# A change to a kernel

A Trainium2 kernel in raw Bass. Each change is traced through the code before it is run; then its result is given, and at the end why.

## The inputs

The reference program's inputs, by name, type and shape:

~~~text
x: float32 [8, 128, 256]
ctx_2048: float32 [8, 128, 256]
mask_BxS2_bk0: bool [8, 128]
L0_attn_W_attn: float32 [256, 768]
L0_attn_W_proj: float32 [256, 256]
L0_attn_lambda_q1: float32 [256]
L0_attn_lambda_k1: float32 [256]
L0_attn_lambda_q2: float32 [256]
L0_attn_lambda_k2: float32 [256]
L0_xattn_W_fc: float32 [256, 256]
L0_xattn_b_fc: float32 [256]
L0_xattn_W_q: float32 [256, 256]
L0_xattn_b_q: float32 [256]
L0_xattn_W_k: float32 [256, 256]
L0_xattn_b_k: float32 [256]
L0_xattn_W_v: float32 [256, 256, 1, 1]
L0_xattn_b_v: float32 [256]
L0_ffn_ln1_w: float32 [256]
L0_ffn_ln2_w: float32 [256]
L0_ffn_kv_d_w: float32 [256, 64]
L0_ffn_q_d_w: float32 [256, 64]
L0_ffn_k_u_w: float32 [64, 128]
L0_ffn_v_u_w: float32 [64, 256]
L0_ffn_q_u_w: float32 [64, 128]
L0_ffn_rope_k_w: float32 [256, 128]
L0_ffn_rope_q_w: float32 [64, 128]
L0_ffn_o_w: float32 [256, 256]
L0_ffn_sh_gate: float32 [256, 128]
L0_ffn_sh_up: float32 [256, 128]
L0_ffn_sh_down: float32 [128, 256]
L0_ffn_r_gate: float32 [7, 256, 128]
L0_ffn_r_up: float32 [7, 256, 128]
L0_ffn_r_down: float32 [7, 128, 256]
L0_ffn_router_w: float32 [256, 7]
L0_ffn_router_b: float32 [7]
L1_attn_Wq: float32 [256, 256]
L1_attn_Wk: float32 [256, 256]
L1_attn_Wv: float32 [256, 256]
L1_attn_Wo: float32 [256, 256]
L1_attn_gamma: float32 [16]
L1_attn_beta: float32 [16]
L1_ffn_router_w: float32 [64, 256]
L1_ffn_gate_up_proj: float32 [64, 128, 256]
L1_ffn_down_proj: float32 [64, 256, 64]
L1_ffn_shared_gate_w: float32 [64, 256]
L1_ffn_shared_up_w: float32 [64, 256]
L1_ffn_shared_down_w: float32 [256, 64]
L1_ffn_shared_expert_gate_w: float32 [1, 256]
~~~

## The kernel

This version passes the check below. Parts that the changes do not touch are left out, as marked.

~~~python
from contextlib import ExitStack
import numpy as np
import concourse.bass as bass
from concourse import mybir
F32 = mybir.dt.float32
BF16 = mybir.dt.bfloat16
U8 = mybir.dt.uint8
ALU = mybir.AluOpType
ACT = mybir.ActivationFunctionType
AX_X = mybir.AxisListType.X
P = 128
NB = 8
D = 256
KC = D // P
NH = 16
HD = D // NH
EPS = 1e-5
# ... lines 18 to 34 left out
class Phase:
    total = {}
    def __init__(self, name, fires, turns=NB):
        self.name, self.fires = name, fires
        self.base = dict(Phase.total)
        for s, n in fires.items():
            Phase.total[s] = Phase.total.get(s, 0) + n * turns
def build(nc, t_in, out):
    Phase.total = {}
    common = {"xcur": 1, "xt_ps": 1, "xt_sb": 1}
    attn = dict(common, qk_ps=1, v_ps=1, va_sb=1, mv_sb=1, s_ps=2, o_ps=1, rec=1, o_sb=1,
                z_sb=1)
    norm = dict(bst=1, bag=1, bve=1, bpw=1, x_out=1)
    soft = dict(attn, mx=2, sub=2, exp=2, pt_ps=4, pt_a=2, pt_d=2)
    proj = dict(ot_ps=1, ot_sb=1, pr_ps=1)
    ATTN0 = Phase("attn0", dict(soft, **norm, qk_a=1, **proj))
    XATTN0 = Phase("xattn0", dict(soft, **norm, qk_a=1, rf_ps=1, rf_sb=1, rn_ps=1, xbv=1, x_ref=1))
    MLA0 = Phase("mla0", dict(soft, rms_v=1, rms_e=1, rms_p=1, xc0=1, lat_ps=1, lat_sb=1, rope_a=1, rope_b=1, raw_p=1,
# ... lines 53 to 66 stand in the diff
            return ctx.enter_context(nc.sbuf_tensor(name, shape, dt))
        def sem(name):
            return ctx.enter_context(nc.semaphore(name))
        X = sb("X", [P, NB, D])
        H = sb("H", [P, NB, D])
        CTX = sb("CTX", [P, NB, D])
        CTXT = sb("CTXT", [P, KC, NB, P])
        HT = sb("HT", [P, KC, NB, P])
        VA = sb("VA", [P, NB, NH, HD + 1])
        W = {n: sb(n, [P, c]) for n, c in WEIGHTS.items()}
        R = {n: sb("row_" + n, [P, c]) for n, c in ROWS.items()}
# ... lines 78 to 81 left out
        VALID = sb("VALID", [P, NB])
# ... lines 83 to 85 left out
        neghalf = sb("neghalf", [P, 32])
# ... lines 87 to 91 left out
        xT = sb("xT", [P, KC, P])
# ... lines 93 to 99 left out
        SM = sb("SM", [P, NH, P])
        PR = sb("PR", [P, NH, P])
        PT = sb("PT", [P, NH, P])
        mx = sb("mx", [P, NH])
        rec = sb("rec", [P, NH])
        O = sb("O", [P, D])
        OT = sb("OT", [P, KC, P])
        z = sb("z", [P, D])
        bst = sb("bst", [P, 6])
# ... lines 109 to 114 stand in the diff
        fms = sb("fms", [P, 4, 2 * NH])
        lg = sb("lg", [P, E1])
# ... lines 117 to 131 left out
        S = ctx.enter_context(nc.psum_tensor("S", [P, 2048], F32))
# ... lines 133 to 139 left out
        sems = {n: sem("s_" + n) for n in names}
# ... lines 141 to 146 left out
        s_gu, s_sil, s_h0, s_hid, s_dn = sem("s_gu"), sem("s_sil"), sem("s_h0"), sem("s_hid"), sem("s_dn")
        WGROUP = {"w0_qk": "a", "w0_v": "a", "w0_o": "a", "wx_fc": "b", "wx_q": "b", "wx_k": "b", "wx_v": "b",
# ... lines 149 to 158 stand in the diff
            eng.wait_ge(sems[s], v)
        s_apart = {"dve": sem("s_apart_dve"), "pool": sem("s_apart_pool")}
        def apart(eng, who):
            eng.sem_inc(s_apart[who], 1)
        def at(buf, i):
            return buf[:, i, :] if isinstance(i, int) else buf[:, bass.ds(i, 1), :]
# ... lines 165 to 173 left out
        MOES = {
# ... lines 175 to 182 left out
        def _(sp):
# ... lines 184 to 201 left out
            def moe(name, which):
                m = MOES[name]
                dr, u0, n_blocks = m["dram"], m["u0"], m["n"]
# ... lines 205 to 207 left out
                def load_b(n, slot):
# ... lines 209 to 211 left out
                    first = isinstance(n, int) and n == 0
# ... lines 213 to 217 left out
                if which == 1:
                    sp.wait_ge(s_dn, u0)
                load_w(0, 0)
                load_w(1, 1)
                with sp.Fori(0, NB) as i:
                    wait(sp, m["prev"], "cbt_sb", i, 1)
                    sp.dma_start(dr[:, bass.ds(i * P, P)], cbT[0:m["cols"], bass.ds(i, 1), :]).then_inc(s_cbd[which], 16)
                sp.wait_ge(s_cbd[which], 16 * NB)
                load_b(0, 0)
                load_b(1, 1)
                with sp.Fori(0, (n_blocks - 2) // 2) as j:
                    for k in range(2):
                        sp.wait_ge(s_dn, j * 4 + (u0 + 2 + 2 * k))
                        load_w(j * 2 + (2 + k), k)
                        load_b(j * 2 + (2 + k), k)
                if n_blocks % 2:
                    sp.wait_ge(s_dn, u0 + 2 * (n_blocks - 2))
                    load_w(n_blocks - 1, 0)
                    load_b(n_blocks - 1, 0)
# ... lines 237 to 268 stand in the diff
            pool.memset(VA[:, :, :, HD:HD + 1], 1.0).then_inc(s_pinit, 1)
            for j in range(9):
# ... lines 271 to 275 left out
            pool.wait_ge(s_cst, 16)
            pool.wait_ge(s_pinit, N_INIT)
# ... lines 278 to 288 stand in the diff
                if "rms_v" in ph.fires:
                    wait(pool, ph, "rms_v", i)
                    wait(pool, ph, "xcur", i)
                    pool.tensor_copy(xraw[:, :], at(src, i)).then_inc(sems["xc0"], 1)
                    power(ph, i, "rms_e", "rms_p", rms[:, 2:3], rms[:, 1:2])
                    wait(pool, ph, "rms_p", i, 1)
                    apart(pool, "pool")
# ... lines 296 to 301 stand in the diff
                        pool.tensor_copy(HT[:, :, i, :], xT[:, :, :]).then_inc(sems["ht"], 1)
                    else:
                        pool.tensor_copy(HT[:, :, bass.ds(i, 1), :], xT[:, :, :]).then_inc(sems["ht"], 1)
                    return
                if ph is XATTN1:
                    return
                if ph is XATTN0:
                    if isinstance(i, int) and i == 0:
# ... lines 310 to 312 left out
                    pool.tensor_tensor(at(X, i), at(X, i), R["bv"][:, :], ALU.add).then_inc(sems["xbv"], 1)
                if ph is MLA0:
                    wait(pool, ph, "rope_b", i, 1)
                    wait(pool, ph, "s_ps", i)
                    wait(pool, ph, "mv_sb", i)
                    pool.tensor_tensor(stat[:, :, :], rope1[:, 0:KC, :], rope2[:, 0:KC, :], ALU.add)
                    pool.tensor_tensor(raw[:, :, :], rope1[:, KC:2 * KC, :], rope2[:, KC:2 * KC, :], ALU.add).then_inc(sems["raw_p"], 1)
                    wait(pool, ph, "raw_p", i, 1)
                elif ph is ATTN1:
                    power(ph, i, "fm_e", "fm_p", fms[:, 3, :], fms[:, 2, :], 2 * NH)
                    return
                else:
                    wait(pool, ph, "qk_a", i, 1)
                masked(ph, i)
# ... lines 327 to 336 stand in the diff
                wait(pool, ph, "s_ps", i)
                pool.tensor_tensor(
                    mv[:, :, :, :],
# ... lines 340 to 360 stand in the diff
                if ph.name in XT_SCALE:
                    if ph is ROUTE0:
                        wait(act, ph, "ht", i)
                    for k in range(KC):
                        c_ = XT_SCALE[ph.name] + k
                        ins = act.activation(xT[:, k, :], src[:, k, :], ACT.Copy, scale=col(c_))
                    ins.then_inc(sems["xt_sb"], 1)
# ... lines 368 to 373 stand in the diff
                    wait(act, ph, "lg_sb", i, 1)
                    if ph is ROUTE0:
                        act.activation(ex[:, 0:E0], lg[:, 0:E0], ACT.Exp, scale=-1.0).then_inc(sems["lg_e"], 1)
                    else:
                        wait(act, ph, "r2", i, 1)
                        act.activation(ex[:, 0:64], lg[:, 0:64], ACT.Exp, bias=rsm[:, 0:1])
                        act.activation(ex[:, 64:65], lg[:, 64:65], ACT.Exp, scale=-1.0).then_inc(sems["lg_e"], 1)
                    return
                if ph is XATTN1:
# ... lines 383 to 391 left out
                if ph in (ATTN0, XATTN0):
                    wait(act, ph, "qk_ps", i, 1)
                    wait(act, ph, "mv_sb", i)
                    wait(act, ph, "s_ps", i)
                    if ph is ATTN0:
# ... lines 397 to 399 left out
                        act.activation(stat[:, :, :], t0[:, 0:KC, :], ACT.Copy, scale=qscale[:, 0:1]).then_inc(sems["qk_a"], 1)
                    else:
# ... lines 402 to 405 left out
                        ins.then_inc(sems["qk_a"], 1)
                if ph is ATTN1:
                    wait(act, ph, "fm_c", i, 1)
                    act.activation(fm2[:, :, :], fm1[:, :, :], ACT.Square).then_inc(sems["fm_q"], 1)
                wait(act, ph, "v_ps", i, 1)
                dst = VA[:, i, :, 0:HD] if isinstance(i, int) else VA[:, bass.ds(i, 1), :, 0:HD]
# ... lines 412 to 425 stand in the diff
                    wait(act, ph, "mv_sb", i)
# ... lines 427 to 432 stand in the diff
                    if ph is ATTN1:
                        wait(act, ph, "o_ps", i)
                        act.activation(PT[:, hs, :], SM[:, hs, :], ACT.Square, scale=0.25).then_inc(sems["exp"], 1)
                    else:
                        wait(act, ph, "pt_ps", i)
                        act.activation(PR[:, hs, :], SM[:, hs, :], ACT.Exp,
                                       scale=1.0 if ph is ATTN0 else 0.25).then_inc(sems["exp"], 1)
            def c(ph, i):
                if ph in (ROUTE0, ROUTE1):
                    n = E0 if ph is ROUTE0 else E1
                    wait(act, ph, "cbt_ps", i, 1)
                    dst = cbT[0:n, i, :] if isinstance(i, int) else cbT[0:n, bass.ds(i, 1), :]
                    act.activation(dst, OB[0:n, 0:P], ACT.Copy).then_inc(sems["cbt_sb"], 1)
                    return
                if ph is XATTN1:
                    wait(act, ph, "pt_ps", i, 1)
                    act.activation(PT[:, 0, :], T[0][:, 0:P], ACT.Copy).then_inc(sems["pt_a"], 1)
                    return
                if ph is ATTN1:
                    return
# ... lines 453 to 459 stand in the diff
            def experts(m, name):
                u0 = m["u0"]
                def unit(half, u):
                    act.wait_ge(s_gu, u + 1)
                    if not isinstance(u, int) or u >= 2:
                        act.wait_ge(s_h0, u - 1)
                    act.activation(sil[half][:, :], T[half][:, :], ACT.Silu).then_inc(s_sil, 1)
                unit(0, u0)
                unit(1, u0 + 1)
                with act.Fori(0, (m["n"] - 1) // 2) as j:
                    for k in range(4):
                        unit(k % 2, j * 4 + (u0 + 2 + k))
                if m["n"] % 2 == 0:
# ... lines 473 to 479 stand in the diff
            dve.tensor_copy(identb[:, :], ident).then_inc(s_init, 1)
            dve.tensor_copy(negb[:, :], CONST[:, C_NEG:C_NEG + P]).then_inc(s_init, 1)
            dve.wait_ge(s_row, 16 * len(ROWS))
            lr = R["lam"][:, :].rearrange("p (a n) -> p a n", a=4)
            for j in range(2):
                if j:
                    dve.wait_ge(s_lam, 1)
                dve.tensor_tensor_reduce(out=junk[:, :], in0=lr[:, 2 * j, :], in1=lr[:, 2 * j + 1, :], scale=1.0,
                                         scalar=0.0, op0=ALU.mult, op1=ALU.add,
                                         accum_out=lam[:, j:j + 1]).then_inc(s_lam, 1)
            dve.wait_ge(s_lame, 1)
            dve.tensor_tensor(lam[:, 4:5], lam[:, 2:3], lam[:, 3:4], ALU.subtract).then_inc(s_lam, 1)
            dve.wait_ge(s_lam, 3)
            c8 = float(8 ** -0.5)
            dve.tensor_scalar(lam[:, 5:6], lam[:, 4:5], 0.2, -c8, ALU.add, ALU.mult).then_inc(s_init, 1)
# ... lines 495 to 508 stand in the diff
                    dve.tensor_tensor(at(X, i), M[:, 0:D], at(X, i), ALU.add).then_inc(sems["x_ref"], 1)
                if ph is MLA0:
                    wait(dve, ph, "qk_ps", i, 1)
                    wait(dve, ph, "raw_p", i)
                    for s, tb, cc, dst in ((0, T[0], C_COS, rope1), (1, T[1], C_SIN, rope2)):
                        dve.tensor_tensor(dst[:, :, :], tb[:, :].rearrange("p (k t) -> p k t", t=P),
                                          CONST[:, cc:cc + P].unsqueeze(1).to_broadcast([P, 2 * KC, P]),
                                          ALU.mult).then_inc(sems["rope_a" if s == 0 else "rope_b"], 1)
                if ph is ATTN1:
                    feature_map(ph, i)
                if ph is ROUTE0:
                    route0(ph, i)
                if ph is ROUTE1:
                    route1(ph, i)
# ... lines 523 to 571 left out
                dve.tensor_copy(lg[:, :], M[:, 256:256 + E1]).then_inc(sems["lg_sb"], 1)
# ... lines 573 to 591 left out
            def b(ph, i):
                if ph in (ROUTE0, ROUTE1):
                    return
                if ph is XATTN1:
                    def row(m_):
                        return at(m_, i)
                    if isinstance(i, int) and i == 0:
                        dve.wait_ge(s_mk2, 1)
                    wait(dve, ph, "s_ps", i, 1)
                    wait(dve, ph, "exp", i)
                    dve.tensor_tensor(SM[:, 2, :], S[:, 0:P], row(MK), ALU.mult).then_inc(sems["mk_a"], 1)
                    wait(dve, ph, "mk_a", i, 1)
                    dve.tensor_tensor(SM[:, 3, :], SM[:, 2, :], row(MKN), ALU.add).then_inc(sems["mk_b"], 1)
                    wait(dve, ph, "mk_b", i, 1)
                    dve.tensor_reduce(mx[:, 0:1], SM[:, 3, :], AX_X, ALU.max).then_inc(sems["mxr"], 1)
                    wait(dve, ph, "mxr", i, 1)
                    dve.tensor_scalar(SM[:, 1, :], SM[:, 3, :], mx[:, 0:1], None, ALU.subtract).then_inc(sems["mx"], 1)
                    return
                for h in range(2):
                    hs = slice(8 * h, 8 * h + 8)
                    s_in = S[:, 1024 * h:1024 * h + 1024].rearrange("p (h t) -> p h t", h=8)
                    wait(dve, ph, "s_ps", i, h + 1)
                    if ph is ATTN1:
                        wait(dve, ph, "exp", i)
                        dve.tensor_tensor(SM[:, hs, :], s_in, tri.unsqueeze(1).to_broadcast([P, 8, P]),
                                          ALU.mult).then_inc(sems["sub"], 1)
                        continue
                    dve.tensor_reduce(mx[:, hs], s_in, AX_X, ALU.max).then_inc(sems["mx"], 1)
                    wait(dve, ph, "mx", i, h + 1)
                    wait(dve, ph, "exp", i)
                    dve.tensor_tensor(SM[:, hs, :], s_in, mx[:, hs].unsqueeze(2).to_broadcast([P, 8, P]),
                                      ALU.subtract).then_inc(sems["sub"], 1)
            def c(ph, i):
                if ph in (ROUTE0, ROUTE1, XATTN1):
                    return
                if ph is not ATTN1:
                    for q in (1, 3):
                        wait(dve, ph, "pt_ps", i, q + 1)
                        dve.tensor_copy(PT[:, 4 * q:4 * q + 4, :], T[1][:, :]).then_inc(sems["pt_d"], 1)
                ob = OB[:, 0:NH * (HD + 1)].rearrange("p (h d) -> p h d", h=NH)
                wait(dve, ph, "o_ps", i, 1)
                den = ob[:, :, HD:HD + 1]
                if ph is ATTN1:
                    dve.tensor_scalar(mx[:, :], den, EPS, None, ALU.add).then_inc(sems["ze"], 1)
                    wait(dve, ph, "ze", i, 1)
                    den = mx[:, :]
                dve.reciprocal(rec[:, :], den).then_inc(sems["rec"], 1)
                wait(dve, ph, "rec", i, 1)
                wait(dve, ph, "z_sb", i)
                dve.tensor_tensor(O[:, :].rearrange("p (h d) -> p h d", h=NH), ob[:, :, 0:HD],
                                  rec[:, :].unsqueeze(2).to_broadcast([P, NH, HD]), ALU.mult).then_inc(sems["o_sb"], 1)
            def layernorm(ph, i):
                wait(dve, ph, "z_sb", i, 1)
                dve.bn_stats(bst[:, :], z[:, :]).then_inc(sems["bst"], 1)
                wait(dve, ph, "bst", i, 1)
                apart(dve, "dve")
                dve.bn_aggr(bag[:, :], bst[:, :]).then_inc(sems["bag"], 1)
                wait(dve, ph, "bag", i, 1)
# ... lines 650 to 656 stand in the diff
                if ph is XATTN0:
                    wait(dve, ph, "o_sb", i, 1)
                    dve.tensor_tensor(z[:, :], O[:, :], at(X, i), ALU.add).then_inc(sems["z_sb"], 1)
                elif ph is XATTN1:
                    wait(dve, ph, "pr_ps", i, 1)
                    dve.reciprocal(rec[:, 1:2], rec[:, 0:1]).then_inc(sems["rec"], 1)
                    wait(dve, ph, "rec", i, 1)
                    v = VALID[:, i:i + 1] if isinstance(i, int) else VALID[:, bass.ds(i, 1)]
                    dve.tensor_tensor(rec[:, 2:3], rec[:, 1:2], v, ALU.mult).then_inc(sems["rv"], 1)
                    wait(dve, ph, "rv", i, 1)
                    dve.scalar_tensor_tensor(z[:, :], in0=OB[:, 0:D], scalar=rec[:, 2:3], in1=at(X, i),
                                             op0=ALU.mult, op1=ALU.add).then_inc(sems["z_sb"], 1)
                elif ph is ATTN0:
                    wait(dve, ph, "pr_ps", i, 1)
                    dve.scalar_tensor_tensor(z[:, :], in0=OB[:, 0:D], scalar=OUT0, in1=at(X, i),
                                             op0=ALU.mult, op1=ALU.add).then_inc(sems["z_sb"], 1)
                elif ph is MLA0:
                    wait(dve, ph, "pr_ps", i, 1)
                    dve.tensor_tensor(at(H, i), OB[:, 0:D], at(X, i), ALU.add).then_inc(sems["z_sb"], 1)
# ... lines 676 to 683 stand in the diff
                layernorm(ph, i)
            def experts(m, name):
                u0 = m["u0"]
                ub = [M, OB]
                def unit(half, u, slot, k):
                    dve.wait_ge(s_sil, u + 1)
                    if not isinstance(u, int) or u >= 2:
                        dve.wait_ge(s_hid, u - 1)
                        dve.wait_ge(s_dn, u - 1)
                    dve.scalar_tensor_tensor(hid0[half][:, :], in0=ub[half][:, :], scalar=m["scale"],
                                             in1=sil[half][:, :], op0=ALU.mult, op1=ALU.mult).then_inc(s_h0, 1)
                    dve.wait_ge(s_blk[slot], landed(dve, name, k))
                    dve.wait_ge(s_h0, u + 1)
                    dve.tensor_tensor(hid[half][:, :], hid0[half][:, :], wb[slot][:, 512 * half:512 * half + 512],
                                      ALU.mult).then_inc(s_hid, 1)
                unit(0, u0, 0, 1)
                unit(1, u0 + 1, 0, 1)
                with dve.Fori(0, (m["n"] - 1) // 2) as j:
                    for k in range(4):
                        slot = 1 - k // 2
                        unit(k % 2, j * 4 + (u0 + 2 + k), slot, j + (1 if slot else 2))
                if m["n"] % 2 == 0:
# ... lines 706 to 719 stand in the diff
            def mm(out_, lhsT, rhs, start=True, stop=True, **kw):
                return pe.matmul(out_, lhsT, rhs, start=start, stop=stop, **kw)
            def over_k(out_, lhsT, rhs):
# ... lines 723 to 738 stand in the diff
                if ph in (ROUTE0, ROUTE1):
                    n = E0 if ph is ROUTE0 else E1
                    w = wv("w_rt0" if ph is ROUTE0 else "w_rt1")
                    if first:
                        pe.wait_ge(s_w["d" if ph is ROUTE0 else "e"], NW["d" if ph is ROUTE0 else "e"])
# ... lines 744 to 749 stand in the diff
                        pe.wait_ge(s_w["a"], NW["a"])
                    w, v = wv("w0_qk"), wv("w0_v")
                    for c in range(4):
                        ins = over_k(t0[:, c, :], lambda k: w[:, k, c * P:c * P + P], lambda k: xT[:, k, :])
                    ins.then_inc(sems["qk_ps"], 1)
                if ph is XATTN0:
                    if first:
# ... lines 757 to 759 left out
                    cx = CTXT[:, :, i, :] if isinstance(i, int) else CTXT[:, :, bass.ds(i, 1), :]
                    if not first:
                        wait(pe, ph, "qk_a", i)
# ... lines 763 to 796 left out
                if ph is ATTN1:
                    if first:
                        pe.wait_ge(s_w["e"], NW["e"])
                    w, v = wv("w1_qk"), wv("w1_v")
# ... lines 801 to 821 stand in the diff
                        pe.wait_ge(s_init, 2)
                else:
# ... lines 824 to 831 stand in the diff
                        mm(bank, identb[:, :], negb[:, :].unsqueeze(1).to_broadcast([P, 4, P]), stop=False)
# ... lines 833 to 843 stand in the diff
                    wait(pe, ph, "exp", i, 1)
                    pe.transpose(T[0][:, 0:P], PR[:, 0, :], ident).then_inc(sems["pt_ps"], 1)
                    cx = CTX[:, i, :] if isinstance(i, int) else CTX[:, bass.ds(i, 1), :]
                    if isinstance(i, int):
                        pe.wait_ge(s_ctx, 16)
                    wait(pe, ph, "pt_a", i, 1)
                    wait(pe, ph, "z_sb", i)
                    if 1:
                        mm(OB[:, 0:D], PT[:, 0, :], cx).then_inc(sems["pr_ps"], 1)
                    return
                def pv(q):
                    if ph is ATTN1:
                        wait(pe, ph, "exp", i, q // 2 + 1)
# ... lines 857 to 863 left out
                wait(pe, ph, "z_sb", i)
                if ph is ATTN1:
                    wait(pe, ph, "va_sb", i, 1)
# ... lines 867 to 869 left out
                for q in range(4):
# ... lines 871 to 877 stand in the diff
                        ins = pe.transpose(T[q % 2][:, h * P:h * P + P], PR[:, 4 * q + h, :], ident)
                    ins.then_inc(sems["pt_ps"], 1)
                    if q >= 1:
                        if q == 1:
# ... lines 882 to 913 stand in the diff
            def experts(m, name):
                u0, n_blocks, prev = m["u0"], m["n"], m["prev"]
                ub = [M, OB]
                wait(pe, prev, "ht", NB)
                wait(pe, prev, "lg_sb", NB)
                wait(pe, prev, "cbt_sb", NB)
                wait(pe, m["ph"], "z_sb", 0)
                wait(pe, m["ph"], "sub", 0)
                wait(pe, m["ph"], "mk_a", 0)
# ... lines 923 to 943 left out
                with pe.Fori(0, (n_blocks - 1) // 2) as j:
                    for k in range(4):
                        slot, half = 1 - k // 2, k % 2
                        u = j * 4 + (u0 + 2 + k)
                        gate_up(half, u, slot, j + (1 if slot else 2))
                        down(1 - half, j * 4 + (u0 + 1 + k), (0, 1, 1, 0)[k])
                if n_blocks % 2 == 0:
                    u = u0 + 2 * (n_blocks - 1)
# ... lines 952 to 954 left out
                    down(0, u, 1)
# ... lines 956 to 962 stand in the diff
    c[:, C_ID:C_ID + P] = p == t
# ... lines 964 to 978 left out
def kernel(**inputs):
# ... lines 980 to 987 left out
    half = HD // 2
# ... lines 989 to 1052 left out
~~~

## The check

Each version is built for the chip and then run in the instruction-level simulator with its race detector on. The run must end, and the outputs must be finite and agree with the reference within bounds. A version can fail by a data race, a semaphore race, a deadlock, NaN or inf, wrong values, a read of memory that it has not written, or a refusal by the build. The simulator fills memory that was never written with NaN and refuses most reads of bytes that still belong to an earlier tile.

## Change 1, to the kernel above

~~~diff
--- before.py
+++ after.py
@@ -53,14 +53,14 @@
                               xh=1, **proj))
     ROUTE0 = Phase("route0", dict(common, rms_v=1, rms_e=1, rms_p=1, xc0=1, ht=1, lg_ps=1, lg_sb=1, lg_e=1, r1=1, r2=1, r3=1,
                                   r4=1, r5=1, r6=1, cb=1, cbt_ps=1, cbt_sb=1))
-    MOE0 = Phase("moe0", dict(z_sb=1, bst=1, bag=1, bve=1, bpw=1, x_out=1))
+    MOE0 = Phase("moe0", dict(z_sb=8, bst=8, bag=8, bve=2, bpw=2, x_out=8), turns=1)
     ATTN1 = Phase("attn1", dict(attn, **norm, fm_g=1, fm_b=1, fm_s=1, fm_c=1, fm_q=1, fm_v=1, fm_e=1, fm_p=1, fm_y=1, yt_ps=1,
                                 qk_a=1, sub=2, exp=2, ze=1, **proj))
     XATTN1 = Phase("xattn1", dict(common, s_ps=1, mk_a=1, mk_b=1, mxr=1, mx=1, exp=1, pt_ps=1, pt_a=1, pr_ps=1, rec=1, rv=1,
                                   z_sb=1, bst=1, bag=1, bve=1, bpw=1, x_out=1))
     ROUTE1 = Phase("route1", dict(common, ht=1, lg_ps=1, lg_sb=1, lg_e=1, r1=1, r2=1, r3=1, r4=1, r5=1, r6=1, r7=1,
                                   cb=1, cbt_ps=1, cbt_sb=1))
-    MOE1 = Phase("moe1", dict(z_sb=1, bst=1, bag=1, bve=1, bpw=1, x_out=1))
+    MOE1 = Phase("moe1", dict(z_sb=8, bst=8, bag=8, bve=2, bpw=2, x_out=8), turns=1)
     ctx = ExitStack()
     with ctx:
         def sb(name, shape, dt=F32):
@@ -109,6 +109,11 @@
         bag = sb("bag", [P, 2])
         bve = sb("bve", [P, 1])
         rstd = sb("rstd", [P, 1])
+        Z = H
+        bst8 = sb("bst8", [P, NB, 6])
+        bag8 = sb("bag8", [P, NB, 2])
+        bve8 = sb("bve8", [P, NB])
+        rstd8 = sb("rstd8", [P, NB])
         rms = sb("rms", [P, 4])
         fm1 = sb("fm1", [P, 2 * NH, HD])
         fm2 = sb("fm2", [P, 2 * NH, HD])
@@ -149,10 +154,12 @@
                   "cols": "b", "wm_lat": "c", "wm_kx": "c", "wm_kr": "c", "wm_up": "c", "wm_qr": "c", "wm_o": "c",
                   "w_rt0": "d", "w1_qk": "e", "w1_v": "e", "w1_o": "e", "w_rt1": "e"}
         NW = {g: 16 * sum(1 for v in WGROUP.values() if v == g) for g in "abcde"}
-        def wait(eng, ph, s, i, k=0):
+        def wait(eng, ph, s, i, k=0, past=False):
             per = ph.fires.get(s, 0)
-            if per == 0 and not isinstance(i, int):
+            if per == 0 and (k or not (isinstance(i, int) or past)):
                 return
+            if per == 0:
+                i = 0
             v = ph.base.get(s, 0) + per * i + k
             if isinstance(v, int) and v <= 0:
                 return
@@ -237,32 +244,27 @@
             moe("moe0", 0)
             moe("moe1", 1)
             with sp.Fori(0, NB) as i:
-                wait(sp, MOE1, "x_out", i, 1)
+                sp.wait_ge(sems["x_out"], i + (MOE1.base["x_out"] + 1))
                 sp.dma_start(out.rearrange("b t d -> t b d")[:, bass.ds(i, 1), :], X[:, bass.ds(i, 1), :]).then_inc(s_out, 16)
             sp.wait_ge(s_out, 16 * NB)
-        def walk(eng, a, b, c, d, experts=None, last=None):
+        def walk(turn, eng, experts=None, last=None):
             for name, chain in (("moe0", [ATTN0, XATTN0, MLA0, ROUTE0]), ("moe1", [ATTN1, XATTN1, ROUTE1])):
-                prev = None
-                for ph in chain:
-                    a(ph, 0)
-                    if prev is not None:
-                        c(prev, NB - 1)
-                        d(prev, NB - 1)
-                    b(ph, 0)
-                    with eng.Fori(1, NB) as i:
-                        a(ph, i)
-                        c(ph, i - 1)
-                        d(ph, i - 1)
-                        b(ph, i)
-                    prev = ph
-                c(prev, NB - 1)
-                d(prev, NB - 1)
+                turn(None, None, (chain[0], 0))
+                for n, ph in enumerate(chain):
+                    prev, nxt = (chain[n - 1] if n else None), (chain[n + 1] if n + 1 < len(chain) else None)
+                    turn((ph, 0), (prev, NB - 1) if prev else None, (ph, 1))
+                    first = 2 if ph in (ATTN0, ROUTE0) else 1
+                    if first == 2:
+                        turn((ph, 1), (ph, 0), (ph, 2))
+                    with eng.Fori(first, NB - 1) as i:
+                        turn((ph, i), (ph, i - 1), (ph, i + 1))
+                    turn((ph, NB - 1), (ph, NB - 2), (nxt, 0) if nxt else None)
+                turn(None, (chain[-1], NB - 1), None)
                 m = MOES[name]
                 if experts is not None:
                     experts(m, name)
                 if last is not None:
-                    with eng.Fori(0, NB) as i:
-                        last(m["ph"], i)
+                    last(m["ph"])
         @block.gpsimd
         def _(pool):
             pool.memset(neghalf[:, :], -0.5).then_inc(s_pinit, 1)
@@ -278,11 +280,11 @@
             def power(ph, i, s_in, s_out_, out_, in_, n=1):
                 wait(pool, ph, s_in, i, 1)
                 pool.tensor_tensor(out_, in_, neghalf[:, 0:n], ALU.pow).then_inc(sems[s_out_], 1)
-            def a(ph, i):
+            def a0(ph, i):
                 src = H if ph is ROUTE0 else X
                 if ph is ATTN0:
                     pool.wait_ge(s_x0, 16)
-                    if not isinstance(i, int):
+                    if not isinstance(i, int) or i >= 2:
                         pool.wait_ge(s_x1, 16)
                 wait_src(ph, i)
                 wait(pool, ph, "xt_ps", i)
@@ -296,6 +298,7 @@
                     pool.tensor_scalar(xcur[:, :], xraw[:, :], rms[:, 2:3], None, ALU.mult).then_inc(sems["xcur"], 1)
                 else:
                     pool.tensor_copy(xcur[:, :], at(src, i)).then_inc(sems["xcur"], 1)
+            def a1(ph, i):
                 if ph in (ROUTE0, ROUTE1):
                     wait(pool, ph, "xt_sb", i, 1)
                     if isinstance(i, int):
@@ -327,10 +330,13 @@
             def wait_src(ph, i):
                 before = {"xattn0": ATTN0, "mla0": XATTN0, "attn1": MOE0, "xattn1": ATTN1, "route1": XATTN1}
                 if ph.name in before:
-                    wait(pool, before[ph.name], "x_out", i, 1)
+                    if ph is ATTN1:
+                        pool.wait_ge(sems["x_out"], MOE0.base["x_out"] + 1 + i)
+                    else:
+                        wait(pool, before[ph.name], "x_out", i, 1)
                 if ph is ROUTE0:
                     wait(pool, MLA0, "xh", i, 1)
-            def d(ph, i):
+            def d2(ph, i):
                 if "bve" in ph.fires:
                     power(ph, i, "bve", "bpw", rstd[:, :], bve[:, :])
             def masked(ph, i):
@@ -340,21 +346,32 @@
                     raw[:, :, :].unsqueeze(2).to_broadcast([P, KC, 4, P]),
                     CONST[:, C_MASK:C_MASK + 4].unsqueeze(1).unsqueeze(3).to_broadcast([P, KC, 4, P]),
                     ALU.mult).then_inc(sems["mv_sb"], 1)
-            def b(ph, i):
+            def y(ph, i):
                 if ph is ATTN1:
                     wait(pool, ph, "qk_a", i, 1)
                     masked(ph, i)
-            def c(ph, i):
-                pass
-            walk(pool, a, b, c, d, last=d)
+            def last(ph):
+                for h in range(2):
+                    wait(pool, ph, "bve", 0, h + 1)
+                    pool.tensor_tensor(rstd8[:, 4 * h:4 * h + 4], bve8[:, 4 * h:4 * h + 4], neghalf[:, 0:4],
+                                       ALU.pow).then_inc(sems["bpw"], 1)
+            def turn(now, before, after):
+                if now:
+                    a1(*now)
+                if after:
+                    a0(*after)
+                if now:
+                    y(*now)
+                if before:
+                    d2(*before)
+            walk(turn, pool, last=last)
         @block.scalar
         def _(act):
             act.wait_ge(s_lam, 2)
             act.activation(lam[:, 2:4], lam[:, 0:2], ACT.Exp).then_inc(s_lame, 1)
             act.wait_ge(s_cst, 16)
-            def a(ph, i):
-                first = isinstance(i, int) and i == 0
-                if first and ph is XATTN0:
+            def a0(ph, i):
+                if isinstance(i, int) and ph is XATTN0:
                     act.wait_ge(s_w["b"], NW["b"])
                 wait(act, ph, "xt_ps", i, 1)
                 src = M[:, 0:D].rearrange("p (k t) -> p k t", k=KC)
@@ -368,6 +385,8 @@
                 else:
                     wait(act, ph, "ht", i)
                     act.activation(xT[:, :, :], src, ACT.Copy).then_inc(sems["xt_sb"], 1)
+            def a1(ph, i):
+                first = isinstance(i, int) and i == 0
                 t0 = T[0][:, :].rearrange("p (k t) -> p k t", t=P)
                 t1 = T[1][:, :].rearrange("p (k t) -> p k t", t=P)
                 if ph in (ROUTE0, ROUTE1):
@@ -412,14 +431,7 @@
                 if first:
                     act.wait_ge(s_pinit, N_INIT)
                 act.activation(dst, M[:, 256:512].rearrange("p (h d) -> p h d", h=NH), ACT.Copy).then_inc(sems["va_sb"], 1)
-            def b(ph, i):
-                if ph in (ROUTE0, ROUTE1):
-                    return
-                if ph is XATTN1:
-                    wait(act, ph, "mx", i, 1)
-                    wait(act, ph, "pt_ps", i)
-                    act.activation(PR[:, 0, :], SM[:, 1, :], ACT.Exp, scale=1.0 / 16, accum_out=rec[:, 0:1]).then_inc(sems["exp"], 1)
-                    return
+            def y(ph, i):
                 if ph is ATTN1:
                     t1 = T[1][:, :].rearrange("p (k t) -> p k t", t=P)
                     wait(act, ph, "yt_ps", i, 1)
@@ -427,6 +439,14 @@
                     wait(act, ph, "s_ps", i)
                     act.activation(raw[:, :, :], t1[:, 0:KC, :], ACT.Copy)
                     act.activation(stat[:, :, :], t1[:, KC:2 * KC, :], ACT.Copy).then_inc(sems["qk_a"], 1)
+            def b(ph, i):
+                if ph in (ROUTE0, ROUTE1):
+                    return
+                if ph is XATTN1:
+                    wait(act, ph, "mx", i, 1)
+                    wait(act, ph, "pt_ps", i)
+                    act.activation(PR[:, 0, :], SM[:, 1, :], ACT.Exp, scale=1.0 / 16, accum_out=rec[:, 0:1]).then_inc(sems["exp"], 1)
+                    return
                 for h in range(2):
                     wait(act, ph, "sub", i, h + 1)
                     hs = slice(8 * h, 8 * h + 8)
@@ -453,7 +473,7 @@
                 for q in (0, 2):
                     wait(act, ph, "pt_ps", i, q + 1)
                     act.activation(PT[:, 4 * q:4 * q + 4, :], T[0][:, :], ACT.Copy).then_inc(sems["pt_a"], 1)
-            def d(ph, i):
+            def d1(ph, i):
                 if "ot_ps" in ph.fires:
                     wait(act, ph, "ot_ps", i, 1)
                     act.activation(OT[:, :, :], M[:, 0:D], ACT.Copy).then_inc(sems["ot_sb"], 1)
@@ -473,7 +493,20 @@
                     u = u0 + 2 * (m["n"] - 1)
                     unit(0, u)
                     unit(1, u + 1)
-            walk(act, a, b, c, d, experts)
+            def turn(now, before, after):
+                if now:
+                    a1(*now)
+                if before:
+                    c(*before)
+                if after:
+                    a0(*after)
+                if now:
+                    y(*now)
+                if before:
+                    d1(*before)
+                if now:
+                    b(*now)
+            walk(turn, act, experts)
         @block.vector
         def _(dve):
             dve.wait_ge(s_cst, 16)
@@ -495,14 +528,14 @@
             dve.wait_ge(s_init, 3)
             dve.scalar_tensor_tensor(qscale[:, :], in0=CONST[:, C_SEL + 1:C_SEL + 2], scalar=lam[:, 5:6],
                                      in1=CONST[:, C_SEL:C_SEL + 1], op0=ALU.mult, op1=ALU.add).then_inc(s_lam, 1)
-            def a(ph, i):
-                first = isinstance(i, int) and i == 0
+            def a0(ph, i):
                 if "rms_v" in ph.fires:
                     wait(dve, ph, "xc0", i, 1)
                     dve.tensor_tensor_reduce(out=junk[:, :], in0=xraw[:, :], in1=xraw[:, :], scale=1.0, scalar=0.0,
                                              op0=ALU.mult, op1=ALU.add, accum_out=rms[:, 0:1]).then_inc(sems["rms_v"], 1)
                     wait(dve, ph, "rms_v", i, 1)
                     dve.tensor_scalar(rms[:, 1:2], rms[:, 0:1], 1.0 / D, EPS, ALU.mult, ALU.add).then_inc(sems["rms_e"], 1)
+            def a1(ph, i):
                 if ph is XATTN0:
                     wait(dve, ph, "rn_ps", i, 1)
                     wait(dve, ph, "xbv", i, 1)
@@ -650,7 +683,7 @@
                 dve.tensor_scalar(bve[:, :], bag[:, 1:2], EPS, None, ALU.add).then_inc(sems["bve"], 1)
                 wait(dve, ph, "bpw", i, 1)
                 dve.tensor_scalar(at(X, i), z[:, :], bag[:, 0:1], rstd[:, 0:1], ALU.subtract, ALU.mult).then_inc(sems["x_out"], 1)
-            def d(ph, i):
+            def d2(ph, i):
                 if ph in (ROUTE0, ROUTE1):
                     return
                 wait(dve, ph, "x_out", i)
@@ -676,8 +709,6 @@
                     wait(dve, ph, "z_sb", i, 1)
                     dve.tensor_tensor(at(X, i), at(H, i), at(X, i), ALU.add).then_inc(sems["xh"], 1)
                     return
-                elif ph in (MOE0, MOE1):
-                    dve.tensor_tensor(z[:, :], S[:, bass.ds(i * D, D)], at(X, i), ALU.add).then_inc(sems["z_sb"], 1)
                 else:
                     wait(dve, ph, "pr_ps", i, 1)
                     dve.tensor_tensor(z[:, :], OB[:, 0:D], at(X, i), ALU.add).then_inc(sems["z_sb"], 1)
@@ -706,14 +737,43 @@
                     u = u0 + 2 * (m["n"] - 1)
                     unit(0, u, 1, m["n"] // 2)
                     unit(1, u + 1, 1, m["n"] // 2)
-                dve.wait_ge(s_dn, u0 + 2 * m["n"])
                 if name == "moe0":
                     dve.wait_ge(s_mk, 16)
                     dve.tensor_copy(MK[:, :, :].rearrange("p b t -> p (b t)"), MKU[:, :].bitcast(U8)).then_inc(s_init, 1)
                     dve.wait_ge(s_init, 4)
                     dve.tensor_reduce(VALID[:, :], MK[:, :, :], AX_X, ALU.max)
                     dve.tensor_scalar(MKN[:, :, :], MK[:, :, :], -NEG, NEG, ALU.mult, ALU.add).then_inc(s_mk2, 1)
-            walk(dve, a, b, c, d, experts, d)
+            def last(ph):
+                m = MOES[ph.name]
+                for h in range(2):
+                    dve.wait_ge(s_dn, m["u0"] + 2 * m["n"] - 1 + h)
+                    for i in range(4 * h, 4 * h + 4):
+                        dve.tensor_tensor(Z[:, i, :], S[:, i * D:i * D + D], X[:, i, :], ALU.add).then_inc(sems["z_sb"], 1)
+                    wait(dve, ph, "z_sb", 0, 4 * h + 4)
+                    for i in range(4 * h, 4 * h + 4):
+                        dve.bn_stats(bst8[:, i, :], Z[:, i, :]).then_inc(sems["bst"], 1)
+                    wait(dve, ph, "bst", 0, 4 * h + 4)
+                    for i in range(4 * h, 4 * h + 4):
+                        dve.bn_aggr(bag8[:, i, :], bst8[:, i, :]).then_inc(sems["bag"], 1)
+                    wait(dve, ph, "bag", 0, 4 * h + 4)
+                    dve.tensor_scalar(bve8[:, 4 * h:4 * h + 4], bag8[:, 4 * h:4 * h + 4, 1], EPS, None, ALU.add).then_inc(sems["bve"], 1)
+                for h in range(2):
+                    wait(dve, ph, "bpw", 0, h + 1)
+                    for i in range(4 * h, 4 * h + 4):
+                        dve.tensor_scalar(X[:, i, :], Z[:, i, :], bag8[:, i, 0:1], rstd8[:, i:i + 1],
+                                          ALU.subtract, ALU.mult).then_inc(sems["x_out"], 1)
+            def turn(now, before, after):
+                if now:
+                    a1(*now)
+                if before:
+                    c(*before)
+                if after:
+                    a0(*after)
+                if now:
+                    b(*now)
+                if before:
+                    d2(*before)
+            walk(turn, dve, experts, last)
         @block.tensor
         def _(pe):
             pe.wait_ge(s_cst, 16)
@@ -723,16 +783,16 @@
                 for k in range(KC):
                     ins = mm(out_, lhsT(k), rhs(k), start=(k == 0), stop=(k == KC - 1))
                 return ins
-            def a(ph, i):
-                first = isinstance(i, int) and i == 0
+            def a0(ph, i):
                 wait(pe, ph, "xcur", i, 1)
                 wait(pe, ph, "va_sb", i)
-                if ph is XATTN1 or ph in (ROUTE0, ROUTE1):
-                    wait(pe, ph, "lg_sb", i)
+                wait(pe, ph, "lg_sb", i)
                 wait(pe, ph, "xt_sb", i)
                 for k in range(KC):
                     ins = pe.transpose(M[:, k * P:k * P + P], xcur[:, k * P:k * P + P], ident)
                 ins.then_inc(sems["xt_ps"], 1)
+            def a1(ph, i):
+                first = isinstance(i, int) and i == 0
                 t0 = T[0][:, :].rearrange("p (k t) -> p k t", t=P)
                 t1 = T[1][:, :].rearrange("p (k t) -> p k t", t=P)
                 wait(pe, ph, "xt_sb", i, 1)
@@ -744,6 +804,11 @@
                     over_k(M[:, 256:256 + n], lambda k: xT[:, k, :], lambda k: w[:, k, :]).then_inc(sems["lg_ps"], 1)
                     return
                 if ph is XATTN1:
+                    cx = CTXT[:, :, i, :] if isinstance(i, int) else CTXT[:, :, bass.ds(i, 1), :]
+                    wait(pe, ph, "mk_a", i)
+                    if first:
+                        wait(pe, ph, "sub", i)
+                    over_k(S[:, 0:P], lambda k: xT[:, k, :], lambda k: cx[:, k]).then_inc(sems["s_ps"], 1)
                     return
                 if ph is ATTN0:
                     if first:
@@ -801,21 +866,16 @@
                     over_k(T[0][:, :], lambda k: xT[:, k, :], lambda k: w[:, k, :]).then_inc(sems["qk_ps"], 1)
                 src = rT[:, KC:2 * KC, :] if ph is XATTN0 else xT[:, :, :]
                 over_k(M[:, 256:512], lambda k: src[:, k, :], lambda k: v[:, k, :]).then_inc(sems["v_ps"], 1)
-            def b(ph, i):
-                if ph in (ROUTE0, ROUTE1):
-                    return
-                if ph is XATTN1:
-                    cx = CTXT[:, :, i, :] if isinstance(i, int) else CTXT[:, :, bass.ds(i, 1), :]
-                    wait(pe, ph, "mk_a", i)
-                    wait(pe, ph, "sub", i)
-                    over_k(S[:, 0:P], lambda k: xT[:, k, :], lambda k: cx[:, k]).then_inc(sems["s_ps"], 1)
-                    return
+            def y(ph, i):
                 if ph is ATTN1:
                     wait(pe, ph, "fm_y", i, 1)
                     y = fm1[:, :, :].rearrange("p h d -> p (h d)")
                     for c in range(4):
                         ins = pe.transpose(T[1][:, c * P:c * P + P], y[:, c * P:c * P + P], ident)
                     ins.then_inc(sems["yt_ps"], 1)
+            def b(ph, i, half):
+                if ph in (ROUTE0, ROUTE1, XATTN1):
+                    return
                 wait(pe, ph, "mv_sb", i, 1)
                 if ph is MLA0:
                     if isinstance(i, int) and i == 0:
@@ -824,8 +884,8 @@
                     wait(pe, ph, "qk_a", i, 1)
                 wait(pe, ph, "sub", i)
                 if ph is ATTN1 and isinstance(i, int):
-                    wait(pe, MOE0, "z_sb", NB)
-                for j in range(4):
+                    wait(pe, MOE0, "z_sb", 1)
+                for j in (2 * half, 2 * half + 1):
                     c, r = j // 2, 64 * (j % 2)
                     bank = S[:, 512 * j:512 * j + 512]
                     if ph is MLA0:
@@ -833,11 +893,12 @@
                     ins = mm(bank, stat[r:r + 64, c, :], mv[r:r + 64, c, :, :], start=ph is not MLA0)
                     if j % 2:
                         ins.then_inc(sems["s_ps"], 1)
-            def c(ph, i):
+            def c(ph, i, now):
                 if ph in (ROUTE0, ROUTE1):
                     n = E0 if ph is ROUTE0 else E1
                     wait(pe, ph, "cb", i, 1)
                     wait(pe, ph, "cbt_sb", i)
+                    wait(pe, ph, "z_sb", i, past=True)
                     pe.transpose(OB[0:n, 0:P], cbs[:, 0:n], ident).then_inc(sems["cbt_ps"], 1)
                     return
                 if ph is XATTN1:
@@ -871,7 +932,7 @@
                     if q % 2 == 0:
                         wait(pe, ph, "exp", i, q // 2 + 1)
                     if q == 0:
-                        c_free(ph, i)
+                        free(now)
                     if q >= 2:
                         wait(pe, ph, "pt_d" if q % 2 else "pt_a", i, 1)
                     for h in range(4):
@@ -882,32 +943,26 @@
                             wait(pe, ph, "va_sb", i, 1)
                         pv(q - 1)
                 pv(3)
-            def c_free(ph, i):
-                if isinstance(i, int) and i == NB - 1:
-                    nxt = {"attn0": XATTN0, "xattn0": MLA0}.get(ph.name)
-                    if nxt is XATTN0:
-                        wait(pe, nxt, "qk_a", 0, 1)
-                    if nxt is MLA0:
-                        wait(pe, nxt, "rope_b", 0, 1)
-                    return
-                wait(pe, ph, "qk_a", i + 1, 1)
-                wait(pe, ph, "rope_b", i + 1, 1)
-            def d(ph, i):
+            def free(now):
+                if now:
+                    ph, i = now
+                    wait(pe, ph, "qk_a", i, 1)
+                    wait(pe, ph, "rope_b", i, 1)
+            def d1(ph, i, after):
                 if "ot_ps" not in ph.fires:
                     return
-                last = isinstance(i, int) and i == NB - 1
-                if not last:
-                    wait(pe, ph, "va_sb", i + 1, 1)
-                elif ph is ATTN0:
-                    wait(pe, XATTN0, "va_sb", 0, 1)
-                elif ph is MLA0:
-                    wait(pe, ROUTE0, "lg_sb", 0, 1)
-                elif ph is ATTN1:
-                    wait(pe, XATTN1, "xt_sb", 0, 1)
+                if after:
+                    wait(pe, *after_xt(after))
                 wait(pe, ph, "o_sb", i, 1)
                 for k in range(KC):
                     ins = pe.transpose(M[:, k * P:k * P + P], O[:, k * P:k * P + P], ident)
                 ins.then_inc(sems["ot_ps"], 1)
+            def after_xt(after):
+                ph, i = after
+                return ph, "xt_sb", i, 1
+            def d2(ph, i):
+                if "ot_ps" not in ph.fires:
+                    return
                 w = wv({"attn0": "w0_o", "mla0": "wm_o", "attn1": "w1_o"}[ph.name])
                 wait(pe, ph, "ot_sb", i, 1)
                 over_k(OB[:, 0:D], lambda k: OT[:, k, :], lambda k: w[:, k, :]).then_inc(sems["pr_ps"], 1)
@@ -956,7 +1011,23 @@
                     down(1, u + 1, 1)
                 else:
                     down(1, u0 + 2 * n_blocks - 1, 0)
-            walk(pe, a, b, c, d, experts)
+            def turn(now, before, after):
+                if now:
+                    a1(*now)
+                if before:
+                    c(*before, now)
+                if after:
+                    a0(*after)
+                if now:
+                    y(*now)
+                    b(*now, 0)
+                if before:
+                    d1(*before, after)
+                if now:
+                    b(*now, 1)
+                if before:
+                    d2(*before)
+            walk(turn, pe, experts)
 def constants():
     c = np.zeros((P, C_END), np.float32)
     p, t = np.arange(P)[:, None], np.arange(P)[None, :]
~~~

### Trace

1. The hunks, in order.
 - Phase: MOE0 and MOE1 get `turns=1` with z_sb, bst, bag and x_out at 8, bve and bpw at 2.
 - Buffers: Z is an alias of H; new bst8, bag8, bve8, rstd8.
 - `wait`: new `past` argument; a count that a phase never fires becomes its base.
 - SP: the output loop waits x_out by an explicit number.
 - `walk`: `turn(now, before, after)` replaces a, c, d, b; the x transposes run one turn ahead.
 - Pool: a1, a0, y, d2; batched pow over neghalf[:, 0:4].
 - Scalar: a1, c, a0, y, d1, b.
 - Vector: a1, c, a0, b, d2, so b(i) comes before d2(i-1); batched last norm.
 - Tensor: a1, c, a0, y, b half 0, d1, b half 1, d2; the XATTN1 score matmul moves into a1.

2. Counts. MOE0 z_sb was 1 per turn times 8; it is now 8 times 1, so later bases agree. bve and bpw fall from 8 to 2, and both their waits and their increments use the new base. Pool's ATTN1 source wait is `MOE0.base["x_out"] + 1 + i`, for i=0..7 the values base+1..base+8. SP waits MOE1 base+1..base+8. PE's `wait(pe, MOE0, "z_sb", 1)` is base+8*1. These agree.

3. `wait` with a count that is not fired: k=1 returns, so `free((ROUTE0,0))` waits for nothing, and ROUTE0 uses no rope or qk_a. With an int i and k=0 it waits for the base. `past=True` in PE's ROUTE0 c waits for all z_sb through MLA0 before OB is overwritten. Closed.

4. Small batches. bst8, bag8, bve8 and rstd8 come to (48+16+8+8)*4 = 320 bytes per partition, which is little. neghalf has 32 columns and 4 are used. bag8 is written before bve8 reads it, behind bag 4h+4; rstd8 is written by Pool behind bve h+1 and read behind bpw h+1. H was last needed by Pool's ROUTE0 copies; the experts read HT, and PE passes `wait(pe, prev, "ht", NB)`. Overwriting H as Z is ordered.

5. Does the last norm read S while PE still writes it? For h=0 the wait is u0+2n-1, all units but the last. The unit of half 1 multiplies by `wb[slot][:, 512*half:...]`, token columns 512..1023, so its down should target token tiles 4..7, S columns 1024..2047. The down lines are left out; what is printed fits banks 0 and 1 being finished for h=0, with h=1 waiting for the last.

6. xT: Scalar's a0(i+1) overwrites it behind xt_ps(i+1). PE has by then issued every a1(i) matmul, the moved XATTN1 scores included, and the Trainium skill on TensorE says that matmuls complete in program order. In ROUTE phases Pool's HT copy is covered by `wait(act, ph, "ht", i)`. Closed.

7. Bank M, middle turn i=3 of ATTN0. PE's a0(4) waits va_sb base+4, so Scalar has read v of turn 3. d1(2) waits xt_sb base+5, so Scalar has read the transposes of turn 4. d2(2) waits ot_sb before the next a1 writes M[:, 256:512]. No two engines meet in M there.

8. Is there a cycle in MLA0? Pool's a0(i+1) waits for DVE's a0(i+1), which stands behind DVE's c(i-1). That needs pt_ps(i-1) and o_ps(i-1), from PE's c(i-1), which needs exp(i-1) from the previous turn. PE's d1(i-1) needs xt_sb(i+1) and o_sb(i-1), both ahead of DVE's b(i); only b half 1 follows d1, and DVE's b needs it last. DVE's d2(i-1) waits pr_ps behind sub(i) only through earlier s_ps. No cycle is seen.

9. XATTN1 scores. PE's a1(0) waits the sub base, all ATTN1 reads of S; a1(i) waits mk_a base+i, DVE's last read of S[:, 0:P]. DVE's SM[:, 2, :] write waits exp base+i. These hold.

10. What else did the old order b-after-d protect on DVE in XATTN1? Scalar's b writes a second output: `act.activation(PR[:, 0, :], SM[:, 1, :], ACT.Exp, scale=1.0 / 16, accum_out=rec[:, 0:1])`. DVE's d2 reads it: `dve.reciprocal(rec[:, 1:2], rec[:, 0:1])`. There is a single rec[:, 0:1] for all turns.
 Before the change DVE ran d(i-1), then b(i). Scalar's b(i) waits `mx` i+1, which DVE's b(i) fires, so the read of turn i-1 lay before the write of turn i.
 Now DVE runs b(i), which fires mx(i), and only then d2(i-1).

11. Numbers, counts relative to the bases, turn now=1, before=0. DVE b(1) fires mx=2. Scalar b(1) needs mx>=2 and `wait(act, ph, "pt_ps", i)`, pt_ps>=1. PE's c(0) fires pt_ps=1 with its transpose, ahead of pr_ps=1. DVE's d2(0) waits x_out base, then pr_ps>=1, and reads rec[:, 0:1] holding turn 0's sum. Scalar b(1) waits neither for rec nor for z_sb.
 Does an earlier Scalar wait help? Its c(0) waits pt_ps=1; its a0(2) waits xt_ps=3, which rests on xcur(2) and `x_out` of ATTN1, not of XATTN1; d1 has no ot_ps in this phase. PE's a0(2) waits va_sb and lg_sb bases and xt_sb. Nothing there derives from DVE's rec increment of turn 0.

12. Could the XATTN1 lines left out of Scalar's a1 wait for it? They stand in a1(1), ahead of c(0). A wait there for rec of turn 0 would hold back pt_a(0), which PE needs for pr_ps(0), which DVE needs for that rec: a cycle. So no such wait can be there. The same shape repeats for i=2..7. At i=0 the previous user of rec is ATTN1's c(7), which precedes b(0) on DVE, so that turn is ordered.

13. Weighing. Scalar's write of rec[:, 0:1] for turn i and DVE's read for turn i-1 have no order in either direction; if the write wins, turn i-1 is also scaled by the wrong sum. The lack of an order holds on every schedule, and the race detector should report it before an output comparison. No earlier fault was established in ATTN0 through MOE0. The forecast is a data race on rec[:, 0:1] in XATTN1 at turn 1.

Verdict before the run: it fails with a data race (chance of passing: 5 in 100).

### Result

The version failed with a data race.

~~~text
RaceCondition: Single-core race (core 0)
WRITE(rec) without proper synchronization with prior op READ(rec) which is DVE instruction #663, but this WRITE is only synchronized with DVE instructions through #662.
Prior Instruction I-2224 : DVE Reciprocal wait:S[s_pr_ps]>=R[DVE_tmp_2221] out=[dt.float32@rec_set+1:[[16, 128], [1, 1]]] in=[dt.float32@rec_set:[[16, 128], [1, 1]]]  update:S[s_rec]++1
Current Instruction I-1240 : ACT Activation wait:S[s_pt_ps]>=R[Activation_tmp_1228] out=[dt.float32@PR_set:[[2048, 128], [1, 128]], dt.float32@rec_set:[[16, 128], [1, 1]]] in=[dt.float32@SM_set+128:[[2048, 128], [1, 128]], 0, 0.0625, 0] func=ActivationFunctionType.Exp  update:S[s_exp]++1
~~~

## Trying a fix

Steps 10 and 11 found it: DVE #663, I-2224, is the reciprocal reading `rec[:, 0:1]`, and I-1240 is Scalar's next `accum_out` write, synchronized only through DVE #662. Scalar must also wait for the previous turn's `rec` increment; DVE's new order can stay.

~~~diff
--- before.py
+++ after.py
@@ -446,4 +446,5 @@
                     wait(act, ph, "mx", i, 1)
                     wait(act, ph, "pt_ps", i)
+                    wait(act, ph, "rec", i)
                     act.activation(PR[:, 0, :], SM[:, 1, :], ACT.Exp, scale=1.0 / 16, accum_out=rec[:, 0:1]).then_inc(sems["exp"], 1)
                     return
~~~

XATTN1 fires `rec` once per turn, so base+i counts the reciprocals of turns 0 to i-1. The wait closes no cycle: DVE's b(i) needs only exp(i-1), and pr_ps(i-1) needs pt_a(i-1), which Scalar's c(i-1) fires before b(i). The next `rec` increment follows exp(i), hence the wait. The remaining risk is a hidden fault in ROUTE1 or MOE1, whose lines are partly left out; passing is likely. Chance of passing: 85 in 100.

The patched version passed the check.

The run passed, so the new wait orders the write of `rec[:, 0:1]` after its previous reader; the patched version was not run on a chip. It cures the fault and keeps the change, but, as before the change, Scalar's exponential of turn i must wait for PE's `pr_ps` matmul of turn i-1, which the reciprocal waits for; alternating accumulator cells (not tried) would remove the need for the `rec` wait. The forecast's "needs only exp(i-1)" is false: DVE's `b(i)` also has `wait(dve, ph, "s_ps", i, 1)`, fired in PE's `a1(i)` ahead of `c(i-1)`.

## Why change 1 failed

The deciding rule comes from the Trainium skill's architecture overview: engines run in parallel, and unsynchronised access to the same memory is a real hazard. The old `walk` ran `d(ph, i - 1)` before `b(ph, i)`, so `mx` also covered the read of the accumulator. A chip could scale turn i-1 by the wrong sum (not run).

The trace in hindsight. The forecast was right. Steps 10 and 11 decided it, by asking what the old order protected and listing Scalar's waits before the accumulator write.

One side remark in step 11 is false: "PE's a0(2) waits va_sb and lg_sb bases". XATTN1 fires neither, and 2 is reached as a loop expression, so `if per == 0 and (k or not (isinstance(i, int) or past))` returns and no wait is emitted. The finding stands.

Step 5 rested on left-out `down` lines. Step 12 dealt with Scalar's left-out lines by a sound cycle argument. The message settles the doubt over a hidden ordering; the pass of the patched version settles, for the simulator, the batched norm and the MLA0 order of steps 4, 5 and 8.

To carry over. When a software pipeline moves an engine's late stage behind the next turn's early stage, list each single-buffered location the late stage reads or writes, `accum_out` targets included, and check that each conflicting access by another engine is still ordered against it.
